# A change to a kernel

A Trainium2 kernel in raw Bass. Each change is traced through the code before it is run; then its result is given, and at the end why.

## The inputs

From the reference program:

~~~python
kernel_name = 'mk_decoder_preln_d1_seqx_r4_f80cf7'
~~~

The reference program's inputs, by name, type and shape:

~~~text
x: float32 [4, 512, 256]
ctx_1024: float32 [4, 512, 256]
L0_attn_w_qkv: float32 [256, 3072]
L0_attn_w_out: float32 [1024, 256]
L0_ffn_w_router: float32 [256, 8]
L0_ffn_w1: float32 [8, 256, 512]
L0_ffn_w3: float32 [8, 256, 512]
L0_ffn_w2: float32 [8, 512, 256]
L0_ffn_sw1: float32 [256, 512]
L0_ffn_sw3: float32 [256, 512]
L0_ffn_sw2: float32 [512, 256]
~~~

## The kernel

This version passes the check below. Parts that the changes do not touch are left out, as marked.

~~~python
from contextlib import ExitStack
import concourse.bass as bass
import concourse.mybir as mybir
from concourse.alu_op_type import AluOpType as ALU
F32 = mybir.dt.float32
BF16 = mybir.dt.bfloat16
U32 = mybir.dt.uint32
I32 = mybir.dt.int32
ACT = mybir.ActivationFunctionType
AXX = mybir.AxisListType.X
P = 128
B, S, D = 4, 512, 256
T = B * S
NT = T // P
QT = S // P
DC = D // P
H = 16
DH = 64
HP = H * DH // P
W = 64
KW = W + P
XD = D // H
XS = 6 * XD
HG = 4
NG = H // HG
NE = 8
F = 512
FC = F // P
TOP = 2
MT = (TOP * T + NE * (P - 1)) // P
assert MT % 2 == 1
SLOTS = MT * P
# ... lines 33 to 35 left out
RING = (4, 5, 7)
def decoder_layer(nc, x, ctx, w_qkv, w_out, w_router, w1, w3, w2, sw1, sw3, sw2, out):
    with ExitStack() as es:
        def sb(name, shape, dt=F32):
            return es.enter_context(nc.sbuf_tensor(name, shape, dt))
        def sem(name):
            return es.enter_context(nc.semaphore(name))
        ps = es.enter_context(nc.psum_tensor("ps", [P, 8, 512], F32))
        xs = sb("xs", [P, NT, D])
        xn = sb("xn", [P, NT, D])
        xnT = sb("xnT", [P, DC, T])
# ... lines 47 to 50 left out
        ident = sb("ident", [P, P])
        ident_b = sb("ident_b", [P, P], BF16)
        mask = sb("mask", [P, 2, KW], BF16)
        WREG = NE * DC * F
        region_a = sb("region_a", [P, 2 * WREG])
        region_b = sb("region_b", [P, 19200])
        def planner(region):
            at = [0]
# ... lines 59 to 71 left out
        wqkv = view(DC, 3, P)
        wo = view(D)
        qa = view(2, S)
        qb = view(2, S)
        kt = view(2, W + S)
        vv = view(2, QT, P)
        pr = region_a[:, 8192:8192 + 4096].rearrange("p (i t h k) -> p i t h k", i=2, t=QT, h=2)
        prT = view(2, QT, KW)
        oT = view(S)
        nmax = sb("nmax", [P, 2, 2 * QT])
# ... lines 82 to 84 left out
        cs = view(NT, D)
        qp = view(H, S, dt=BF16)
        kp = view(H, S, dt=BF16)
        vp = view(QT, H, 32)
        view_split = planner(region_b)
        view_split(3 * NT * D + 2048)
        part = view_split(2, 3, S, dt=BF16)
        rest = view_split(2, S)
        ex = view(2, HG, S)
        xoT = view(S)
        xnm = sb("xnm", [P, 2, HG, QT])
        xm2 = sb("xm2", [P, 2, 2, HG, QT], BF16)
        xmT = sb("xmT", [2 * HG, S], BF16)
        xr = sb("xr", [P, QT, HG])
        xo = sb("xo", [P, QT, HG, XD])
        view = planner(region_a)
        w1s = view(NE, DC * F)
        w3s = view(NE, DC * F)
        view = planner(region_b)
        w2s = view(NE, FC * D)
        wa = view(DC, F)
        wb = view(DC, F)
        wc = view(FC, D)
# ... lines 108 to 114 stand in the diff
        wr = sb("wr", [P, DC, NE])
        lmax = sb("lmax", [P, NT])
        lg = sb("lg", [P, NT, NE])
        top = sb("top", [P, NT, 8])
        tix = sb("tix", [P, NT, 8], U32)
        tixf = sb("tixf", [P, NT, TOP])
        gsum = sb("gsum", [P, NT])
        gate = sb("gate", [P, NT, TOP])
        iota8 = sb("iota8", [P, NE])
        iota_mt = sb("iota_mt", [1, MT])
        hot = sb("hot", [P, TOP, NT, NE])
        sel = sb("sel", [P, NT, NE])
        before = sb("before", [P, P])
# ... lines 128 to 133 left out
        slot_f = sb("slot_f", [P, TOP, NT])
        slot = sb("slot", [P, TOP, NT], U32)
# ... lines 136 to 138 left out
        zrow = sb("zrow", [P, D])
        xsort = nc.dram_tensor("xsort", (SLOTS, D), F32, kind="Internal").ap()
        ysort = nc.dram_tensor("ysort", (SLOTS, D), F32, kind="Internal").ap()
        scr_q = nc.dram_tensor("scr_q", (H, 3, XD, T), BF16, kind="Internal").ap()
        scr_k = nc.dram_tensor("scr_k", (H, 3, XD, T), BF16, kind="Internal").ap()
        x_loaded = [sem(f"x_loaded{b}") for b in range(B)]
        c_loaded = sem("c_loaded")
        stats_ready, mv_ready, var_ready, std_ready = sem("stats_ready"), sem("mv_ready"), sem("var_ready"), sem("std_ready")
        rstd_ready, xn_ready = sem("rstd_ready"), sem("xn_ready")
        turned, xnT_ready = sem("turned"), sem("xnT_ready")
        zeroed, consts_ready = sem("zeroed"), sem("consts_ready")
        hi_ready, rest1_ready, mid_ready, parts_ready = sem("hi_ready"), sem("rest1_ready"), sem("mid_ready"), sem("parts_ready")
        parts_stored = [sem("parts_stored0"), sem("parts_stored1")]
        wqkv_loaded, wo_loaded = sem("wqkv_loaded"), sem("wo_loaded")
        q_filled, k_filled, v_filled = sem("q_filled"), sem("k_filled"), sem("v_filled")
        q_ready, k_ready, v_ready = sem("q_ready"), sem("k_ready"), sem("v_ready")
        scores_filled, max_ready, exp_done = sem("scores_filled"), sem("max_ready"), sem("exp_done")
        rinv_ready, probs_ready = sem("rinv_ready"), sem("probs_ready")
        prT_filled, prT_ready = sem("prT_filled"), sem("prT_ready")
        oT_filled, oT_ready, y_filled = sem("oT_filled"), sem("oT_ready"), sem("y_filled")
        x1_ready = sem("x1_ready")
        split_loaded = [sem(f"split_loaded{g}") for g in range(NG)]
        vp_ready = sem("vp_ready")
        xs_filled = sem("xs_filled")
        nmax_ready, part1_ready, m2_ready = sem("nmax_ready"), sem("part1_ready"), sem("m2_ready")
        m2T_filled, m2T_ready, m_loaded = sem("m2T_filled"), sem("m2T_ready"), sem("m_loaded")
        st_filled, ex_ready, pv_done = sem("st_filled"), sem("ex_ready"), sem("pv_done")
        xoT_ready, xoN_filled, xr_ready, xo_ready, x2_ready = sem("xoT_ready"), sem("xoN_filled"), sem("xr_ready"), sem("xo_ready"), sem("x2_ready")
        wr_loaded, logits_filled, route = sem("wr_loaded"), sem("logits_filled"), sem("route")
        e_ready, exp_e_ready, counts_filled, sel_ready = sem("e_ready"), sem("exp_e_ready"), sem("counts_filled"), sem("sel_ready")
        owner_ready, slots_ready, xsort_zeroed, xsorted = sem("owner_ready"), sem("slots_ready"), sem("xsort_zeroed"), sem("xsorted")
        w13_loaded, w2_loaded, shared_loaded = sem("w13_loaded"), sem("w2_loaded"), sem("shared_loaded")
        h_filled, silu_ready, h_ready = sem("h_filled"), sem("silu_ready"), sem("h_ready")
        e_filled, e_added, x3_stored = sem("e_filled"), sem("e_added"), sem("x3_stored")
        rows_loaded = [sem("rows_loaded0"), sem("rows_loaded1")]
# ... lines 174 to 181 stand in the diff
        wqkv_in = w_qkv.rearrange("(c p) (s h n) -> c p s h n", p=P, s=3, h=HP)
        wo_in = w_out.rearrange("(h p) n -> h p n", p=P)
        w1_in, w3_in = (w.rearrange("e (c p) f -> e p c f", p=P) for w in (w1, w3))
        w2_in = w2.rearrange("e (c p) d -> p e c d", p=P)
        xsort_t, ysort_t = (r.rearrange("(j p) d -> j p d", p=P) for r in (xsort, ysort))
        sw1_in, sw3_in, sw2_in = (w.rearrange("(c p) f -> p c f", p=P) for w in (sw1, sw3, sw2))
        def ln_vector(dve, n, x_waits):
            for t in range(NT):
                for s, v in x_waits(t):
                    dve.wait_ge(s, v)
                nc.vector.bn_stats(stats[:, t, :], xs[:, t, :]).then_inc(stats_ready, 1)
            dve.wait_ge(stats_ready, NT * (n + 1))
            for t in range(NT):
                nc.vector.bn_aggr(mv[:, t, :], stats[:, t, :]).then_inc(mv_ready, 1)
            dve.wait_ge(mv_ready, NT * (n + 1))
            nc.vector.tensor_scalar(rstd[:, :], mv[:, :, 1], EPS, None, ALU.add).then_inc(var_ready, 1)
            dve.wait_ge(std_ready, n + 1)
            nc.vector.reciprocal(rstd[:, :], std[:, :]).then_inc(rstd_ready, 1)
            dve.wait_ge(rstd_ready, n + 1)
            for t in range(NT):
                nc.vector.tensor_scalar(xn[:, t, :], xs[:, t, :], mv[:, t, 0:1], rstd[:, t:t + 1],
                                        ALU.subtract, ALU.mult).then_inc(xn_ready, 1)
        def ln_scalar(act, n):
            act.wait_ge(var_ready, n + 1)
            nc.scalar.activation(std[:, :], rstd[:, :], ACT.Sqrt).then_inc(std_ready, 1)
        def turn(pe, src, b, c, bank, done):
# ... lines 208 to 230 stand in the diff
                step(2 * i + 2, 0, not last, i)
            two(0)
            with eng.Fori(1, MT // 2 - 1) as i:
                two(i)
            two(MT // 2 - 1, last=True)
        block = es.enter_context(nc.Block())
        @block.sync
        def _(sp):
            for b in range(B):
                sp.dma_start(xs[:, QT * b:QT * (b + 1), :], x_in[b]).then_inc(x_loaded[b], 16)
            for c in range(DC):
                sp.dma_start(wqkv[:, c, :, :], wqkv_in[c, :, :, 0, :]).then_inc(wqkv_loaded, 16)
            sp.dma_start(wo[:, :], wo_in[0]).then_inc(wo_loaded, 16)
            sp.dma_start(cs[:, :, :], c_in).then_inc(c_loaded, 16)
            def store_parts(scr, n0):
                for n in range(B * DC):
                    b, c = n // DC, n % DC
                    sp.wait_ge(parts_ready, n0 + n + 1)
                    for i in range(3):
                        sp.dma_start(scr[c * 8:(c + 1) * 8, i, :, b * S:(b + 1) * S], part[:, n % 2, i, :]).then_inc(parts_stored[n % 2], 16)
            sp.wait_ge(zeroed, 1)
# ... lines 252 to 263 stand in the diff
            def load_split(b, g):
                hs = slice(HG * g, HG * (g + 1))
                ts = bass.ds(b * S, S)
                for rows, parts, scr, dst in ((0, (0, 1, 2), scr_q, qp), (3 * XD, (0, 1), scr_q, qp), (5 * XD, (0,), scr_q, qp)):
                    n = XD * len(parts)
                    src = scr.rearrange("h i d t -> (i d) h t")[0:n, hs, ts]
                    sp.dma_start(dst[rows:rows + n, hs, :], src).then_inc(split_loaded[g], 16)
                for seg, i in enumerate((0, 0, 0, 1, 1, 2)):
                    src = scr_k[hs, i, :, ts].rearrange("h d t -> d h t")
                    sp.dma_start(kp[XD * seg:XD * (seg + 1), hs, :], src).then_inc(split_loaded[g], 16)
            def load_max(n, g):
                sp.wait_ge(m2T_ready, n + 1)
                for i in range(2):
                    sp.dma_start(qp[XS + i:XS + i + 1, HG * g:HG * (g + 1), :], xmT[HG * i:HG * (i + 1), :]).then_inc(m_loaded, 16)
            def load_w13(e, which):
                dst, src = ((w1s, w1_in), (w3s, w3_in))[which]
                sp.dma_start(dst[:, bass.ds(e, 1), :].rearrange("p e (c f) -> p (e c) f", c=DC), src[e]).then_inc(w13_loaded, 16)
# ... lines 281 to 283 left out
            with sp.Fori(0, B - 1) as b:
                for g in range(NG):
                    n = b * NG + g
                    load_max(n + 1, (g + 1) % NG)
                    sp.wait_ge(st_filled, 16 * (n + 1))
# ... lines 289 to 295 left out
            sp.dma_start(wr[:, :, :], w_router.rearrange("(c p) e -> p c e", p=P)).then_inc(wr_loaded, 16)
            sp.wait_ge(x2_ready, B * NG)
            for dst, src in ((wa, sw1_in), (wb, sw3_in), (wc, sw2_in)):
                sp.dma_start(dst, src).then_inc(shared_loaded, 16)
            for e in range(NE):
                sp.dma_start(w2s[:, e, :].rearrange("p (c d) -> p c d", c=FC), w2_in[:, e]).then_inc(w2_loaded, 16)
            def load_rows(j, par):
                sp.dma_start(xg[:, par, :], xsort_t[j]).then_inc(rows_loaded[par], 16)
            def store_rows(j, par):
                sp.wait_ge(yrow_ready, j + 1)
                sp.dma_start(ysort_t[j], yrow[:, par, :]).then_inc(y_stored[par], 16)
            sp.wait_ge(xsorted, 16 * TOP * NT)
            load_rows(0, 0)
            load_rows(1, 1)
            sp.wait_ge(rowsT_filled, 1)
            load_rows(2, 0)
            with sp.Fori(0, (MT - 3) // 2) as i:
                for k in range(2):
                    j = 2 * i + k
                    sp.wait_ge(rowsT_filled, j + 2)
                    load_rows(j + 3, (k + 1) % 2)
                    store_rows(j, k)
# ... lines 318 to 324 stand in the diff
        def _(pool):
            nc.gpsimd.memset(zrow[:], 0.0).then_inc(zeroed, 1)
            nc.gpsimd.memset(ident[:], 0.0).then_inc(zeroed, 1)
            nc.gpsimd.memset(mask[:], 0.0).then_inc(zeroed, 1)
            nc.gpsimd.iota(iota8[:], [[1, NE]], base=0, channel_multiplier=0,
                           allow_small_or_imprecise_dtypes=True).then_inc(consts_ready, 1)
            nc.gpsimd.memset(qa[:], 0.0).then_inc(consts_ready, 1)
            nc.gpsimd.memset(qb[:], 0.0).then_inc(consts_ready, 1)
            nc.gpsimd.memset(kt[:], 0.0).then_inc(consts_ready, 1)
            nc.gpsimd.memset(pr[:, :, :, :, 0:W], 0.0).then_inc(consts_ready, 1)
            nc.gpsimd.memset(vp[:], 0.0).then_inc(zeroed, 1)
            pool.wait_ge(zeroed, 4)
            nc.gpsimd.memset(kp[XS:XS + 2, :, :], 1.0).then_inc(consts_ready, 1)
            pool.wait_ge(consts_ready, 6)
            nc.gpsimd.memset(vp[:, :, :, XD:XD + 1], 1.0).then_inc(consts_ready, 1)
            nc.gpsimd.affine_select(out=ident[:], in_=ident[:], compare_op=ALU.not_equal, fill=1.0, base=0,
                                    pattern=[[-1, P]], channel_multiplier=1).then_inc(zeroed, 1)
            for v in range(2):
                nc.gpsimd.affine_select(out=mask[:, v, :], in_=mask[:, v, :], compare_op=ALU.is_ge, fill=MASKED,
                                        base=W, pattern=[[-1, KW]], channel_multiplier=1).then_inc(zeroed, 1)
            pool.wait_ge(zeroed, 7)
            nc.gpsimd.tensor_copy(ident_b[:], ident[:]).then_inc(consts_ready, 1)
            for v in range(2):
                nc.gpsimd.affine_select(out=mask[:, v, :], in_=mask[:, v, :], compare_op=ALU.is_ge, fill=MASKED,
                                        base=-1, pattern=[[1, KW]], channel_multiplier=-1).then_inc(zeroed, 1)
            pool.wait_ge(zeroed, 9)
            nc.gpsimd.memset(mask[:, 0, 0:W], MASKED).then_inc(consts_ready, 1)
# ... lines 352 to 358 left out
            nc.gpsimd.affine_select(out=before[:], in_=before[:], compare_op=ALU.is_gt, fill=0.0, base=0,
                                    pattern=[[1, P]], channel_multiplier=-1).then_inc(consts_ready, 1)
            with pool.Fori(0, HP) as hp:
                for b in range(B):
                    n = hp * B + b
                    pool.wait_ge(rinv_ready, n + 1)
                    for t in range(QT):
                        cur = pr[:, b % 2, t, :, W:]
                        inv = rinv[:, b % 2, 2 * t:2 * t + 2].unsqueeze(2).to_broadcast([P, 2, KW])
                        nc.gpsimd.tensor_tensor(cur, cur, inv, ALU.mult).then_inc(probs_ready, 1)
            pool.wait_ge(c_loaded, 16)
            def values(b):
                src = cs[:, bass.ds(b * QT, QT), :].rearrange("p t (h d) -> p t h d", h=H)
                for t in range(QT):
                    nc.gpsimd.tensor_copy(vp[:, t, :, 0:XD], src[:, t]).then_inc(vp_ready, 1)
            values(0)
            with pool.Fori(1, B) as b:
# ... lines 376 to 380 left out
            for t in range(NT):
                for i in range(TOP):
                    nc.gpsimd.indirect_dma_start(out=xsort, out_offset=bass.IndirectOffsetOnAxis(ap=slot[:, i, t:t + 1], axis=0),
                                                 in_=xn[:, t, :], in_offset=None).then_inc(xsorted, 16)
            pool.wait_ge(y_stored[0], 16 * ((MT + 1) // 2))
            pool.wait_ge(y_stored[1], 16 * (MT // 2))
# ... lines 387 to 396 stand in the diff
            for n in range(B * DC):
                b, c = n // DC, n % DC
                act.wait_ge(turned, n + 1)
                nc.scalar.activation(xnT[:, c, b * S:(b + 1) * S], ps[:, n, :], ACT.Copy).then_inc(xnT_ready, 1)
            def split_scalar(n0, turned0, scale):
                for n in range(B * DC):
                    act.wait_ge(turned, turned0 + n + 1)
                    if n0 + n >= 2:
                        act.wait_ge(parts_stored[n % 2], 48 * ((n0 + n) // 2))
                    nc.scalar.activation(part[:, n % 2, 0, :], ps[:, n, :], ACT.Copy, scale=scale).then_inc(hi_ready, 1)
                    act.wait_ge(rest1_ready, n0 + n + 1)
# ... lines 408 to 415 stand in the diff
                                             bias=nmax[:, b % 2, j:j + 1],
# ... lines 417 to 423 stand in the diff
                act.wait_ge(oT_filled, n + 1)
# ... lines 425 to 442 stand in the diff
                act.wait_ge(m2T_filled, n + 1)
                if not isinstance(n, int) or n >= 1:
                    act.wait_ge(m_loaded, 32 * n)
                nc.scalar.activation(xmT[:, :], ps[0:2 * HG, 7, 0:S // 2].bitcast(BF16), ACT.Copy).then_inc(m2T_ready, 1)
            copy_mT(0)
            def cross_group(n, more):
                for u in range(16):
# ... lines 450 to 454 left out
                    if u == 7 and more:
# ... lines 456 to 458 left out
            with act.Fori(0, B - 1) as b:
# ... lines 460 to 464 left out
            for n in range(B * DC):
                b, c = n // DC, n % DC
                act.wait_ge(turned, 3 * B * DC + n + 1)
                nc.scalar.activation(xnT[:, c, b * S:(b + 1) * S], ps[:, n, :], ACT.Copy).then_inc(xnT_ready, 1)
# ... lines 469 to 479 left out
            def copy_rowsT(j, par):
                act.wait_ge(rowsT_filled, j + 1)
                nc.scalar.activation(xgT[:, par, :, :].rearrange("p c t -> p (c t)"), ps[:, 4, 0:D], ACT.Copy).then_inc(rowsT_ready, 1)
# ... lines 483 to 485 left out
            def copy_y(j, par, i):
# ... lines 487 to 489 left out
                nc.scalar.activation(yrow[:, par, :], ps[:, 6 + par, 0:D], ACT.Copy).then_inc(yrow_ready, 1)
# ... lines 491 to 493 left out
            slot_steps(act, lambda j, par, more, i: (copy_rowsT(j + 1, 1 - par) if more else None, silu_rows(j, par), copy_y(j - 1, 1 - par, i)))
# ... lines 495 to 498 left out
        def _(dve):
            ln_vector(dve, 0, lambda t: [(x_loaded[t // QT], 16)])
            def split_vector(n0, scale):
                for n in range(B * DC):
                    dve.wait_ge(hi_ready, n0 + n + 1)
                    nc.vector.scalar_tensor_tensor(rest[:, n % 2, :], ps[:, n, :], scale, part[:, n % 2, 0, :],
                                                   ALU.mult, ALU.subtract).then_inc(rest1_ready, 1)
                    dve.wait_ge(mid_ready, n0 + n + 1)
# ... lines 507 to 559 stand in the diff
                    h, q2 = u // 2, u % 2
                    dve.wait_ge(xs_filled, 8 * n + u + 1)
                    nc.vector.tensor_reduce(xnm[:, par, h, 2 * q2:2 * q2 + 2], ps[:, 2 * (u % 2):2 * (u % 2) + 2, :], AXX,
                                            ALU.max, negate=True).then_inc(nmax_ready, 1)
            def cross_split_max(n, par):
                dve.wait_ge(nmax_ready, 8 * n + 8)
# ... lines 566 to 569 left out
            def cross_add(n, b, g):
# ... lines 571 to 574 left out
                nc.vector.tensor_tensor(xo[:, :, :, :], sums[:, :, :, 0:XD],
                                        xr[:, :, :].unsqueeze(3).to_broadcast([P, QT, HG, XD]), ALU.mult).then_inc(xo_ready, 1)
                dve.wait_ge(xo_ready, n + 1)
                part_x = xs[:, bass.ds(b * QT, QT), g * HG * XD:(g + 1) * HG * XD]
                nc.vector.tensor_tensor(part_x, part_x, xo[:, :, :, :].rearrange("p t h d -> p t (h d)"),
                                        ALU.add).then_inc(x2_ready, 1)
# ... lines 581 to 583 left out
            def cross_group(n, b, g, more):
                if more:
# ... lines 586 to 606 left out
            for t in range(NT):
                last = nc.vector.max(top[:, t, :], lg[:, t, :])
            then(last)
            for t in range(NT):
                last = nc.vector.max_index(tix[:, t, :], top[:, t, :], lg[:, t, :])
            then(last)
            then(nc.vector.tensor_copy(tixf[:, :, :], tix[:, :, 0:TOP]))
            for i in range(TOP):
                last = nc.vector.tensor_tensor(hot[:, i, :, :], iota8[:, :].unsqueeze(1).to_broadcast([P, NT, NE]),
# ... lines 616 to 641 left out
            then(nc.vector.tensor_tensor(slot_e[:, :, :], slot_e[:, :, :], tiles_f[:, :].unsqueeze(1).to_broadcast([P, NT, NE]), ALU.add))
            for i in range(TOP):
                last = nc.vector.tensor_tensor(hot[:, i, :, :], hot[:, i, :, :], slot_e[:, :, :], ALU.mult)
            then(last)
            then(nc.vector.tensor_reduce(slot_f[:, :, :], hot[:, :, :, :], AXX, ALU.add))
            nc.vector.tensor_copy(slot[:, :, :], slot_f[:, :, :]).then_inc(slots_ready, 1)
            then(nc.vector.tensor_tensor(owner_e[:, :, :], iota_mt[:, :].unsqueeze(2).to_broadcast([1, MT, NE - 1]),
                                         ends[0:1, 1, 4:3 + NE].unsqueeze(1).to_broadcast([1, MT, NE - 1]), ALU.is_ge))
            then(nc.vector.tensor_reduce(owner_f[:, :], owner_e[:, :, :], AXX, ALU.add))
            nc.vector.tensor_copy(owner[:, :], owner_f[:, :]).then_inc(owner_ready, 1)
            def add_shared(b):
                for i in range(2):
                    dve.wait_ge(e_filled, 2 * b + i + 1)
                    two = xs[:, QT * b + 2 * i:QT * b + 2 * i + 2, :].rearrange("p t d -> p (t d)")
                    nc.vector.tensor_tensor(two, two, ps[:, 4 + 2 * (b % 2) + i, :], ALU.add).then_inc(e_added, 1)
# ... lines 657 to 660 left out
            def hid_rows(j, par):
                dve.wait_ge(g_ready, j + 1)
                nc.vector.tensor_tensor(hid[:, par, :], gs[:, par, :], ps[:, 2 * par + 1, :], ALU.mult).then_inc(hid_ready, 1)
            def copy_hidT(j, par):
                dve.wait_ge(hidT_filled, j + 1)
                nc.vector.tensor_copy(hidT[:, par, :, :].rearrange("p m t -> p (m t)"), ps[:, 5, :]).then_inc(hidT_ready, 1)
            hid_rows(0, 0)
            slot_steps(dve, lambda j, par, more, i: (copy_hidT(j - 1, 1 - par), hid_rows(j, par)))
            copy_hidT(MT - 1, (MT - 1) % 2)
# ... lines 670 to 683 stand in the diff
            for n in range(B * DC):
                b, c = n // DC, n % DC
                pe.wait_ge(xn_ready, QT * (b + 1))
                turn(pe, xn, b, c, n, turned)
            pe.wait_ge(c_loaded, 16)
# ... lines 689 to 720 stand in the diff
                        q = (qa, qb)[h][:, b % 2, t * P:(t + 1) * P]
# ... lines 722 to 771 stand in the diff
                turn(pe, xn, b, c, n, turned)
            def cross_scores(n, g, u):
                h, q2 = u // 2, u % 2
                hh = HG * g + h
                if u >= 2 or not isinstance(n, int) or n > 0:
                    pe.wait_ge(nmax_ready, 8 * n + u - 1)
                for j in range(2):
                    mm = nc.tensor.matmul(ps[:, 2 * (u % 2) + j, :], qp[0:XS, hh, (2 * q2 + j) * P:(2 * q2 + j + 1) * P],
                                          kp[0:XS, hh, :], start=True, stop=True)
                mm.then_inc(xs_filled, 1)
            def turn_max(n, par, left=0):
                pe.wait_ge(m2_ready, n + 1)
                if left:
                    pe.wait_ge(x2_ready, left)
                for t in range(QT):
                    o = ps[0:2 * HG, 7, t * P // 2:(t + 1) * P // 2].bitcast(BF16)
                    src = xm2[:, par, :, :, t].rearrange("p i h -> p (i h)")
                    mm = nc.tensor.transpose(o, src, ident_b[:])
                mm.then_inc(m2T_filled, 1)
            def cross_exp_scores(n, g, u):
# ... lines 792 to 794 left out
                mm = nc.tensor.matmul(ps[:, 4 + u % 2, :], kp[0:XS + 2, HG * g + h, k * P:(k + 1) * P], qp[0:XS + 2, HG * g + h, :],
                                      start=True, stop=True)
                mm.then_inc(st_filled, 1)
            def cross_values(n, g, k):
                pe.wait_ge(ex_ready, 16 * n + 4 * k + 4)
                for h in range(HG):
                    mm = nc.tensor.matmul(ps[32 * h:32 * h + 32, 6, :], vp[:, k, HG * g + h, :], ex[:, k % 2, h, :],
# ... lines 802 to 809 left out
            def cross_group(n, b, g, more, more_max):
# ... lines 811 to 829 left out
                for t in range(QT):
                    mm = nc.tensor.transpose(ps[:, 7, t * P:(t + 1) * P], xoT[:, t * P:(t + 1) * P], ident[:])
# ... lines 832 to 843 left out
            for t in range(NT):
                for c in range(DC):
                    mm = nc.tensor.matmul(ps[:, 7, t * NE:(t + 1) * NE], xnT[:, c, t * P:(t + 1) * P], wr[:, c, :],
                                          start=(c == 0), stop=(c == DC - 1))
            mm.then_inc(logits_filled, 1)
            def shared_hidden(b):
                for m in range(FC):
# ... lines 851 to 853 left out
                    for w, bank in ((wa, 2 * (m % 2)), (wb, 2 * (m % 2) + 1)):
                        for c in range(DC):
                            mm = nc.tensor.matmul(ps[:, bank, :], w[:, c, m * P:(m + 1) * P], xnT[:, c, b * S:(b + 1) * S],
                                                  start=(c == 0), stop=(c == DC - 1))
                    mm.then_inc(h_filled, 1)
            def shared_out(b):
# ... lines 860 to 862 left out
                for i in range(2):
                    for j in range(2):
                        t = 2 * i + j
                        for m in range(FC):
                            mm = nc.tensor.matmul(ps[:, 4 + 2 * (b % 2) + i, j * D:(j + 1) * D], ht[:, b % 2, m, t * P:(t + 1) * P],
# ... lines 868 to 881 left out
            def turn_rows(j, par, loads):
                pe.wait_ge(rows_loaded[par], 16 * loads)
                for c in range(DC):
                    mm = nc.tensor.transpose(ps[:, 4, c * P:(c + 1) * P], xg[:, par, c * P:(c + 1) * P], ident[:])
                mm.then_inc(rowsT_filled, 1)
            def rows_hidden(j, par):
                e = pe.value_load(owner[0:1, bass.ds(j, 1)], min_val=0, max_val=NE - 1)
                pe.wait_ge(rowsT_ready, j + 1)
                for w, bank in ((w1s, 2 * par), (w3s, 2 * par + 1)):
                    we = w[:, bass.ds(e, 1), :].rearrange("p e (c f) -> p (e c) f", c=DC)
                    for c in range(DC):
                        mm = nc.tensor.matmul(ps[:, bank, :], xgT[:, par, c, :], we[:, c, :], start=(c == 0), stop=(c == DC - 1))
                mm.then_inc(g13_filled, 1)
            def turn_hid(j, par):
                pe.wait_ge(hid_ready, j + 1)
                for m in range(FC):
                    mm = nc.tensor.transpose(ps[:, 5, m * P:(m + 1) * P], hid[:, par, m * P:(m + 1) * P], ident[:])
                mm.then_inc(hidT_filled, 1)
            def rows_out(j, par):
# ... lines 901 to 903 left out
                for m in range(FC):
                    mm = nc.tensor.matmul(ps[:, 6 + par, 0:D], hidT[:, par, m, :], we[:, m, :], start=(m == 0), stop=(m == FC - 1))
# ... lines 906 to 948 left out
~~~

## The check

Each version is built for the chip and then run in the instruction-level simulator with its race detector on. The run must end, and the outputs must be finite and agree with the reference within bounds. A version can fail by a data race, a semaphore race, a deadlock, NaN or inf, wrong values, a read of memory that it has not written, or a refusal by the build. The simulator fills memory that was never written with NaN and refuses most reads of bytes that still belong to an earlier tile.

## Change 1, to the kernel above

~~~diff
--- before.py
+++ after.py
@@ -108,7 +108,8 @@
         gt = view(2, S)
         ht = view(2, FC, S)
         xg, xgT = xn[:, 0:2, :], xn[:, 2:4, :].rearrange("p i (c t) -> p i c t", c=DC)
-        yrow, yg = xn[:, 4:6, :], xn[:, 6:10, :]
+        yrow = xn[:, 4:6, :]
+        yg = region_a[:, 0:TOP * NT * D].rearrange("p (n d) -> p n d", d=D)
         gs = gt
         hid = ht[:, 0, 0:2, :]
         hidT = ht[:, 0, 2:4, :].rearrange("p i (m t) -> p i m t", m=FC)
@@ -174,8 +175,8 @@
         rowsT_filled, rowsT_ready, g13_filled, g_ready = sem("rowsT_filled"), sem("rowsT_ready"), sem("g13_filled"), sem("g_ready")
         hid_ready, hidT_filled, hidT_ready, yrow_filled, yrow_ready = sem("hid_ready"), sem("hidT_filled"), sem("hidT_ready"), sem("yrow_filled"), sem("yrow_ready")
         y_stored = [sem("y_stored0"), sem("y_stored1")]
-        y_gathered = [sem(f"y_gathered{i}") for i in range(4)]
-        combined = sem("combined")
+        y_gathered = [sem(f"y_gathered{t}") for t in range(NT)]
+        combined0, combined = sem("combined0"), sem("combined")
         x_in = x.rearrange("b (t p) d -> b p t d", p=P)
         c_in = ctx.rearrange("b (t p) d -> p (b t) d", p=P)
         y_out = out.rearrange("b (t p) d -> b p t d", p=P)
@@ -208,23 +209,17 @@
             for t in range(QT):
                 mm = nc.tensor.transpose(ps[:, bank, t * P:(t + 1) * P], src[:, QT * b + t, c * P:(c + 1) * P], ident[:])
             mm.then_inc(done, 1)
-        order = []
-        for b in range(B):
-            if b >= 1:
-                order += [("pT", b - 1, t) for t in range(QT)] + [("y", b - 1, i) for i in range(2)]
-            order += [(s, (b + 1) % B, 0) for s in "qkv"]
-        order += [("pT", B - 1, t) for t in range(QT)] + [("y", B - 1, i) for i in range(2)]
-        bank_of = {use: RING[n % 3] for n, use in enumerate(order)}
-        def bank_left(use, hp, last):
-            at = order.index(use)
-            if last and order[at - 3][0] in "qkv" and order[at - 3][1] == 0:
-                at -= 3
-            if at < 3:
-                return [(x1_ready, 1 + 2 * B * hp), (v_ready, B * hp + 1)]
-            name, b, i = order[at - 3]
-            n = (hp + 1) * B if name in "qkv" and b == 0 else hp * B + b
-            return {"q": [(q_ready, 2 * n + 2)], "k": [(k_ready, n + 1)], "v": [(v_ready, n + 1)],
-                    "pT": [(prT_ready, 7 * n + 2 * i + 1)], "y": [(x1_ready, 2 * n + i + 2)]}[name]
+        def pair_steps(eng, step, finish):
+            def pair(hp, first=False, last=False):
+                for b in range(B):
+                    step(hp, b, not (first and b == 0), not (last and b == B - 1))
+            pair(0, first=True)
+            with eng.Fori(1, HP - 1) as hp:
+                pair(hp)
+            pair(HP - 1, last=True)
+            finish(HP * B - 1, B - 1)
+        BANK = {("pT", 0): 4, ("pT", 1): 5, ("pT", 2): 7, ("pT", 3): 4, ("q", 0): 5, ("k", 0): 7,
+                ("y", 0): 4, ("v", 0): 5, ("y", 1): 7}
         def slot_steps(eng, step):
             def two(i, last=False):
                 step(2 * i + 1, 1, True, i)
@@ -252,12 +247,14 @@
             sp.dma_start(xsort.rearrange("(j p) d -> p j d", p=P),
                          zrow[:, :].unsqueeze(1).to_broadcast([P, MT, D])).then_inc(xsort_zeroed, 16)
             store_parts(scr_k, 0)
-            with sp.Fori(0, HP - 1) as hp:
-                sp.wait_ge(v_filled, hp * B + B)
+            def next_pair(hp):
+                sp.wait_ge(v_filled, hp * B)
                 for c in range(DC):
-                    sp.dma_start(wqkv[:, c, :, :], wqkv_in[c, :, :, hp + 1, :]).then_inc(wqkv_loaded, 16)
-                sp.wait_ge(y_filled, hp * 2 * B + 2 * B)
-                sp.dma_start(wo[:, :], wo_in[hp + 1]).then_inc(wo_loaded, 16)
+                    sp.dma_start(wqkv[:, c, :, :], wqkv_in[c, :, :, hp, :]).then_inc(wqkv_loaded, 16)
+                sp.wait_ge(y_filled, hp * 2 * B)
+                sp.dma_start(wo[:, :], wo_in[hp]).then_inc(wo_loaded, 16)
+            with sp.Fori(1, HP) as hp:
+                next_pair(hp)
             store_parts(scr_q, B * DC)
             for i in range(2):
                 sp.wait_ge(parts_stored[i], 16 * 3 * B * DC)
@@ -318,7 +315,7 @@
             for j in range(MT - 3, MT):
                 store_rows(j, j % 2)
             for b in range(B):
-                sp.wait_ge(combined, 2 * QT * (b + 1))
+                sp.wait_ge(combined, QT * (b + 1))
                 sp.dma_start(y_out[b], xs[:, QT * b:QT * (b + 1), :]).then_inc(x3_stored, 16)
             sp.wait_ge(x3_stored, 16 * B)
         @block.gpsimd
@@ -387,10 +384,8 @@
             for t in range(NT):
                 for i in range(TOP):
                     n = TOP * t + i
-                    if n >= 4:
-                        pool.wait_ge(combined, n - 3)
-                    nc.gpsimd.indirect_dma_start(out=yg[:, n % 4, :], out_offset=None, in_=ysort,
-                                                 in_offset=bass.IndirectOffsetOnAxis(ap=slot[:, i, t:t + 1], axis=0)).then_inc(y_gathered[n % 4], 16)
+                    nc.gpsimd.indirect_dma_start(out=yg[:, n, :], out_offset=None, in_=ysort,
+                                                 in_offset=bass.IndirectOffsetOnAxis(ap=slot[:, i, t:t + 1], axis=0)).then_inc(y_gathered[t], 16)
         @block.scalar
         def _(act):
             ln_scalar(act, 0)
@@ -408,8 +403,9 @@
                     nc.scalar.activation(part[:, n % 2, 1, :], rest[:, n % 2, :], ACT.Copy).then_inc(mid_ready, 1)
             split_scalar(0, B * DC, 1.0)
             def exp_scores(n, b):
-                act.wait_ge(max_ready, n + 1)
                 for t in range(QT):
+                    if t % 2 == 0:
+                        act.wait_ge(max_ready, 2 * n + t // 2 + 1)
                     for h in range(2):
                         j = 2 * t + h
                         nc.scalar.activation(pr[:, b % 2, t, h, W:], ps[:, t, h * KW:(h + 1) * KW], ACT.Exp,
@@ -417,7 +413,7 @@
                                              accum_out=rsum[:, b % 2, j:j + 1]).then_inc(exp_done, 1)
             def copy_q(n, b):
                 act.wait_ge(q_filled, n + 1)
-                bank = bank_of["q", b, 0]
+                bank = BANK["q", 0]
                 nc.scalar.activation(qa[0:DH, b % 2, :], ps[0:DH, bank, :], ACT.Copy, scale=DH ** -0.5).then_inc(q_ready, 1)
                 nc.scalar.activation(qb[DH:P, b % 2, :], ps[DH:P, bank, :], ACT.Copy, scale=DH ** -0.5).then_inc(q_ready, 1)
             def copy_oT(n):
@@ -425,18 +421,14 @@
                 nc.scalar.activation(oT[:, :], ps[:, 6, :], ACT.Copy).then_inc(oT_ready, 1)
             act.wait_ge(consts_ready, 9)
             copy_q(0, 0)
-            def head_pair(hp, last):
-                n0 = hp * B
-                for b in range(B):
-                    exp_scores(n0 + b, b)
-                    if b >= 1:
-                        copy_oT(n0 + b - 1)
-                    if b < B - 1 or not last:
-                        copy_q(n0 + b + 1, (b + 1) % B)
-                copy_oT(n0 + B - 1)
-            with act.Fori(0, HP - 1) as hp:
-                head_pair(hp, False)
-            head_pair(HP - 1, True)
+            def pair_step(hp, b, prior, more):
+                n = hp * B + b
+                if more:
+                    copy_q(n + 1, (b + 1) % B)
+                if prior:
+                    copy_oT(n - 1)
+                exp_scores(n, b)
+            pair_steps(act, pair_step, lambda n, b: copy_oT(n))
             ln_scalar(act, 1)
             split_scalar(B * DC, 2 * B * DC, XD ** -0.5)
             def copy_mT(n):
@@ -507,53 +499,58 @@
                     nc.vector.tensor_tensor(part[:, n % 2, 2, :], rest[:, n % 2, :], part[:, n % 2, 1, :],
                                             ALU.subtract).then_inc(parts_ready, 1)
             split_vector(0, 1.0)
-            def copy_kv(n, b):
-                for filled, ready, name in ((k_filled, k_ready, "k"), (v_filled, v_ready, "v")):
-                    dve.wait_ge(filled, n + 1)
-                    dst = kt[:, b % 2, W:] if name == "k" else vv[:, b % 2, :, :].rearrange("p t n -> p (t n)")
-                    nc.vector.tensor_copy(dst, ps[:, bank_of[name, b, 0], :]).then_inc(ready, 1)
+            def copy_k(n, b):
+                dve.wait_ge(k_filled, n + 1)
+                nc.vector.tensor_copy(kt[:, b % 2, W:], ps[:, BANK["k", 0], :]).then_inc(k_ready, 1)
+            def copy_v(n, b):
+                dve.wait_ge(v_filled, n + 1)
+                nc.vector.tensor_copy(vv[:, b % 2, :, :].rearrange("p t n -> p (t n)"),
+                                      ps[:, BANK["v", 0], :]).then_inc(v_ready, 1)
             def maxima(n, b):
-                dve.wait_ge(scores_filled, QT * (n + 1))
-                s = ps[:, 0:QT, 0:2 * KW].rearrange("p t (h k) -> p t h k", h=2)
-                nc.vector.tensor_reduce(nmax[:, b % 2, :].rearrange("p (t h) -> p t h", h=2), s, AXX, ALU.max,
-                                        negate=True).then_inc(max_ready, 1)
+                for i in range(2):
+                    dve.wait_ge(scores_filled, QT * n + 2 * i + 2)
+                    s = ps[:, 2 * i:2 * i + 2, 0:2 * KW].rearrange("p t (h k) -> p t h k", h=2)
+                    nc.vector.tensor_reduce(nmax[:, b % 2, 4 * i:4 * i + 4].rearrange("p (t h) -> p t h", h=2), s, AXX, ALU.max,
+                                            negate=True).then_inc(max_ready, 1)
             def inverse_sums(n, b):
                 dve.wait_ge(exp_done, 2 * QT * (n + 1))
                 nc.vector.reciprocal(rinv[:, b % 2, :], rsum[:, b % 2, :]).then_inc(rinv_ready, 1)
-            def copy_prT(n, b):
+            def copy_prT(n, t):
+                src = ps[:, BANK["pT", t], :].rearrange("p (h k q) -> p h k q", h=2, k=2)
+                dve.wait_ge(prT_filled, QT * n + t + 1)
+                if t >= 1:
+                    nc.vector.tensor_copy(prT[:, :, t - 1, P:KW], src[:, :, 0, 0:W]).then_inc(prT_ready, 1)
+                nc.vector.tensor_copy(prT[:, :, t, 0:P], src[:, :, 1, :]).then_inc(prT_ready, 1)
+            def add_y(n, b, i):
+                tiles = xs[:, QT * b + 2 * i:QT * b + 2 * i + 2, :].rearrange("p t d -> p (t d)")
+                dve.wait_ge(y_filled, 2 * n + i + 1)
+                nc.vector.tensor_tensor(tiles, tiles, ps[:, BANK["y", i], :], ALU.add).then_inc(x1_ready, 1)
+            dve.wait_ge(consts_ready, 9)
+            copy_k(0, 0)
+            copy_v(0, 0)
+            def pair_step(hp, b, prior, more):
+                n, pb, nb = hp * B + b, (b - 1) % B, (b + 1) % B
+                if prior:
+                    for t in range(QT - 1):
+                        copy_prT(n - 1, t)
+                    copy_prT(n - 1, QT - 1)
+                maxima(n, b)
+                if more:
+                    copy_k(n + 1, nb)
+                if prior:
+                    add_y(n - 1, pb, 0)
+                if more:
+                    copy_v(n + 1, nb)
+                inverse_sums(n, b)
+                if prior:
+                    add_y(n - 1, pb, 1)
+            def pair_finish(n, b):
                 for t in range(QT):
-                    src = ps[:, bank_of["pT", b, t], :].rearrange("p (h k q) -> p h k q", h=2, k=2)
-                    dve.wait_ge(prT_filled, QT * n + t + 1)
-                    if t >= 1:
-                        nc.vector.tensor_copy(prT[:, :, t - 1, P:KW], src[:, :, 0, 0:W]).then_inc(prT_ready, 1)
-                    nc.vector.tensor_copy(prT[:, :, t, 0:P], src[:, :, 1, :]).then_inc(prT_ready, 1)
-            def add_y(n, b):
+                    copy_prT(n, t)
                 for i in range(2):
-                    tiles = xs[:, QT * b + 2 * i:QT * b + 2 * i + 2, :].rearrange("p t d -> p (t d)")
-                    dve.wait_ge(y_filled, 2 * n + i + 1)
-                    nc.vector.tensor_tensor(tiles, tiles, ps[:, bank_of["y", b, i], :], ALU.add).then_inc(x1_ready, 1)
-            dve.wait_ge(consts_ready, 9)
-            nc.vector.sem_inc(x1_ready, 1)
-            copy_kv(0, 0)
-            def head_pair(hp, last):
-                n0 = hp * B
-                for b in range(B):
-                    maxima(n0 + b, b)
-                    if b >= 1:
-                        copy_prT(n0 + b - 1, b - 1)
-                    if b < 1:
-                        copy_kv(n0 + b + 1, (b + 1) % B)
-                    inverse_sums(n0 + b, b)
-                    if b >= 1:
-                        add_y(n0 + b - 1, b - 1)
-                        if b < B - 1 or not last:
-                            copy_kv(n0 + b + 1, (b + 1) % B)
-                copy_prT(n0 + B - 1, B - 1)
-                add_y(n0 + B - 1, B - 1)
-            with dve.Fori(0, HP - 1) as hp:
-                head_pair(hp, False)
-            head_pair(HP - 1, True)
-            ln_vector(dve, 1, lambda t: [(x1_ready, 1 + 2 * HP * B)] if t == 0 else [])
+                    add_y(n, b, i)
+            pair_steps(dve, pair_step, pair_finish)
+            ln_vector(dve, 1, lambda t: [(x1_ready, 2 * HP * B)] if t == 0 else [])
             split_vector(B * DC, XD ** -0.5)
             def cross_max(n, par):
                 for u in range(8):
@@ -670,14 +667,15 @@
             for b in range(SHARED_FIRST, B):
                 hidden(b)
                 add_shared(b)
+            dve.wait_ge(e_added, 2 * B)
             for t in range(NT):
-                for i in range(TOP):
-                    n = TOP * t + i
-                    dve.wait_ge(y_gathered[n % 4], 16 * (n // 4 + 1))
-                    if i:
-                        dve.wait_ge(combined, n)
-                    nc.vector.scalar_tensor_tensor(xs[:, t, :], yg[:, n % 4, :], gate[:, t, i:i + 1], xs[:, t, :],
-                                                   ALU.mult, ALU.add).then_inc(combined, 1)
+                dve.wait_ge(y_gathered[t], 16 * TOP)
+                nc.vector.scalar_tensor_tensor(xs[:, t, :], yg[:, TOP * t, :], gate[:, t, 0:1], xs[:, t, :],
+                                               ALU.mult, ALU.add).then_inc(combined0, 1)
+            for t in range(NT):
+                dve.wait_ge(combined0, t + 1)
+                nc.vector.scalar_tensor_tensor(xs[:, t, :], yg[:, TOP * t + 1, :], gate[:, t, 1:2], xs[:, t, :],
+                                               ALU.mult, ALU.add).then_inc(combined, 1)
         @block.tensor
         def _(pe):
             pe.wait_ge(zeroed, 7)
@@ -689,32 +687,35 @@
             for n in range(B * DC):
                 pe.wait_ge(xnT_ready, n + 1)
                 turn(pe, cs, n // DC, n % DC, n, turned)
-            def await_bank(use, hp, last):
-                for s, v in bank_left(use, hp, last):
-                    pe.wait_ge(s, v)
-                return ps[:, bank_of[use], :]
-            def project(b, hp, last, first=False):
-                if first:
-                    pe.wait_ge(parts_ready, B * DC)
-                pe.wait_ge(wqkv_loaded, 32 * (hp + (b == 0 and not first)) + 32)
-                for s, filled in ((0, q_filled), (1, k_filled), (2, v_filled)):
-                    use = ("qkv"[s], b, 0)
-                    o = ps[:, bank_of[use], :] if first else await_bank(use, hp, last)
-                    if s < 2:
-                        for c in range(DC):
-                            mm = nc.tensor.matmul(o, wqkv[:, c, s, :], xnT[:, c, b * S:(b + 1) * S], start=(c == 0), stop=(c == DC - 1))
-                    else:
-                        for t in range(QT):
-                            for c in range(DC):
-                                k0 = b * S + t * P
-                                mm = nc.tensor.matmul(o[:, t * P:(t + 1) * P], xnT[:, c, k0:k0 + P], wqkv[:, c, 2, :],
-                                                      start=(c == 0), stop=(c == DC - 1))
-                    mm.then_inc(filled, 1)
-            def scores(n, b):
+            left = {}
+            def use_bank(use, n, tells):
+                bank = BANK[use]
+                if bank in left:
+                    s, step, count, m = left[bank]
+                    pe.wait_ge(s, (n + (m - now[0])) * step + count)
+                s, step, count, ahead = tells
+                left[bank] = (s, step, count, now[0] + ahead)
+                return ps[:, bank, :]
+            now = [0]
+            def project_qk(s, b, n):
+                name, filled, ready, each = (("q", q_filled, q_ready, 2), ("k", k_filled, k_ready, 1))[s]
+                o = use_bank((name, 0), n, (ready, each, each, 1))
+                for c in range(DC):
+                    mm = nc.tensor.matmul(o, wqkv[:, c, s, :], xnT[:, c, b * S:(b + 1) * S], start=(c == 0), stop=(c == DC - 1))
+                mm.then_inc(filled, 1)
+            def project_v(b, n):
+                o = use_bank(("v", 0), n, (v_ready, 1, 1, 1))
+                for t in range(QT):
+                    for c in range(DC):
+                        k0 = b * S + t * P
+                        mm = nc.tensor.matmul(o[:, t * P:(t + 1) * P], xnT[:, c, k0:k0 + P], wqkv[:, c, 2, :],
+                                              start=(c == 0), stop=(c == DC - 1))
+                mm.then_inc(v_filled, 1)
+            def scores(n, b, prior):
                 pe.wait_ge(q_ready, 2 * n + 2)
                 pe.wait_ge(k_ready, n + 1)
                 for t in range(QT):
-                    if b >= 1:
+                    if prior:
                         pe.wait_ge(exp_done, 2 * QT * (n - 1) + 2 * t + 2)
                     for h in range(2):
                         o = ps[:, t, h * KW:(h + 1) * KW]
@@ -722,50 +723,69 @@
                         nc.tensor.matmul(o, ident_b[:], mask[:, min(t, 1), :], start=True, stop=False)
                         mm = nc.tensor.matmul(o, q, kt[:, b % 2, t * P:t * P + KW], start=False, stop=True)
                     mm.then_inc(scores_filled, 1)
-            def attend(n, b, hp, last):
-                for t in range(QT):
-                    use = ("pT", b, t)
-                    pe.wait_ge(probs_ready, QT * n + t + 1)
-                    bank = await_bank(use, hp, last)
-                    for h in range(2):
-                        for k in ((1,) if t == 0 else (0, 1)):
-                            o = bank[:, (2 * h + k) * P:(2 * h + k + 1) * P]
-                            mm = nc.tensor.transpose(o, pr[:, b % 2, t, h, k * P:(k + 1) * P], ident[:])
-                    mm.then_inc(prT_filled, 1)
-                pe.wait_ge(prT_ready, 7 * n + 7)
-                pe.wait_ge(v_ready, n + 1)
+            def turn_probs(n, b, t):
+                pe.wait_ge(probs_ready, QT * (n - 1) + t + 1)
+                o = use_bank(("pT", t), n, (prT_ready, 7, 2 * t + 1, -1))
+                for h in range(2):
+                    for k in ((1,) if t == 0 else (0, 1)):
+                        mm = nc.tensor.transpose(o[:, (2 * h + k) * P:(2 * h + k + 1) * P], pr[:, b % 2, t, h, k * P:(k + 1) * P], ident[:])
+                mm.then_inc(prT_filled, 1)
+            def attend(n, b):
+                pe.wait_ge(prT_ready, 7 * n)
+                pe.wait_ge(v_ready, n)
                 for t in range(QT):
                     w = KW if t < QT - 1 else P
                     for h in range(2):
                         mm = nc.tensor.matmul(ps[h * DH:(h + 1) * DH, 6, t * P:t * P + w], vv[:, b % 2, t, h * DH:(h + 1) * DH],
                                               prT[:, h, t, 0:w], start=(t == 0), stop=(t == QT - 1), skip_group_check=True)
                 mm.then_inc(oT_filled, 1)
-            def project_out(n, b, hp, last):
-                pe.wait_ge(oT_ready, n + 1)
-                pe.wait_ge(wo_loaded, 16 * hp + 16)
+            def project_out(n, b, i):
+                pe.wait_ge(oT_ready, n)
+                o = use_bank(("y", i), n, (x1_ready, 2, i + 1, -1))
+                for j in range(2):
+                    t = 2 * i + j
+                    mm = nc.tensor.matmul(o[:, j * D:(j + 1) * D], oT[:, t * P:(t + 1) * P], wo[:, :], start=True, stop=True)
+                mm.then_inc(y_filled, 1)
+            pe.wait_ge(consts_ready, 9)
+            pe.wait_ge(parts_ready, B * DC)
+            pe.wait_ge(wqkv_loaded, 32)
+            now[0] = -1
+            for s in range(2):
+                project_qk(s, 0, -1)
+            project_v(0, -1)
+            def pair_step(hp, b, prior, more):
+                n, pb, nb = hp * B + b, (b - 1) % B, (b + 1) % B
+                now[0] += 1
+                if prior:
+                    for t in range(QT - 1):
+                        turn_probs(n, pb, t)
+                scores(n, b, prior)
+                if prior:
+                    turn_probs(n, pb, QT - 1)
+                if more:
+                    if nb == 0:
+                        pe.wait_ge(wqkv_loaded, 32 * (hp + 1) + 32)
+                    project_qk(0, nb, n)
+                if prior:
+                    attend(n, pb)
+                if more:
+                    project_qk(1, nb, n)
+                if prior:
+                    if pb == 0:
+                        pe.wait_ge(wo_loaded, 16 * hp + 16)
+                    project_out(n, pb, 0)
+                if more:
+                    project_v(nb, n)
+                if prior:
+                    project_out(n, pb, 1)
+            def pair_finish(n, b):
+                now[0] += 1
+                for t in range(QT):
+                    turn_probs(n + 1, b, t)
+                attend(n + 1, b)
                 for i in range(2):
-                    bank = await_bank(("y", b, i), hp, last)
-                    for j in range(2):
-                        t = 2 * i + j
-                        mm = nc.tensor.matmul(bank[:, j * D:(j + 1) * D], oT[:, t * P:(t + 1) * P], wo[:, :],
-                                              start=True, stop=True)
-                    mm.then_inc(y_filled, 1)
-            pe.wait_ge(consts_ready, 9)
-            project(0, 0, False, first=True)
-            def head_pair(hp, last):
-                n0 = hp * B
-                for b in range(B):
-                    scores(n0 + b, b)
-                    if b >= 1:
-                        attend(n0 + b - 1, b - 1, hp, last)
-                        project_out(n0 + b - 1, b - 1, hp, last)
-                    if b < B - 1 or not last:
-                        project((b + 1) % B, hp, last)
-                attend(n0 + B - 1, B - 1, hp, last)
-                project_out(n0 + B - 1, B - 1, hp, last)
-            with pe.Fori(0, HP - 1) as hp:
-                head_pair(hp, False)
-            head_pair(HP - 1, True)
+                    project_out(n + 1, b, i)
+            pair_steps(pe, pair_step, pair_finish)
             for n in range(B * DC):
                 b, c = n // DC, n % DC
                 pe.wait_ge(xn_ready, NT + QT * (b + 1))
~~~

### Trace

1. The diff, in order.
 - `yg` moves from `xn[:, 6:10, :]` to `region_a[:, 0:TOP * NT * D]`. `y_gathered` grows from 4 semaphores to NT = 16, and `combined0` is added.
 - `order`, `bank_of` and `bank_left` give way to `pair_steps` and a fixed `BANK` table over PSUM banks 4, 5 and 7.
 - SP: the weight reload becomes `next_pair(hp)` for hp 1..7, and the output waits become `QT * (b + 1)`.
 - Pool: 32 gathers run without a `combined` wait.
 - ACT: `max_ready` counts two per batch, and the order becomes `copy_q`, `copy_oT`, `exp_scores`.
 - DVE: `copy_kv` is split, `maxima` is halved, and the step is reordered. `sem_inc(x1_ready, 1)` goes, and the combine becomes two passes.
 - PE: `use_bank` derives waits from `left` and `now`; the step is interleaved.

2. `yg` space. TOP*NT*D = 2*16*256 = 8192 floats, and `w1s` has NE*DC*F = 8*2*512 = 8192 at the front of `region_a`. Can a gather overwrite w1 while PE still reads it? Pool waits `y_stored[0]` at 16*20 and `y_stored[1]` at 16*19, with MT = 39. `store_rows(38)` waits `yrow_ready` 39, which follows ACT's copy of `rows_out(38)`, and PE issues that after `rows_hidden(38)`. The Trainium skill's TensorE page says matmuls complete in program order. Every read of `w1s` therefore precedes the gathers. `w3s` starts at 8192 and is untouched. The allocation does not grow.

3. Gathers and counts. `y_gathered[t]` gets two DMAs of 16, and the only wait is 16*TOP = 32, the full total. The skill's DMA page warns that intermediate values on a shared semaphore prove nothing; this wait takes none. Each `yg[:, n, :]` is written once, so dropping the reuse wait leaves no overwrite. The 32 scatters already queue unthrottled in the same shape. The 13 extra semaphores bring the total to about 111.

4. Combine. Pass one waits `e_added` 8 and `y_gathered[t]`, reads `yg[:, 2t]` with gate 0, and increments `combined0`. Pass two waits `combined0` t+1 before rereading `xs[:, t]`, and uses `yg[:, 2t+1]`, covered by the same 32. `e_added` rises by 2 per batch in `add_shared`; some calls are left out, and its `e_filled` index `2 * b + i + 1` fits one call per batch, 8 in all. SP waits `combined` 4, 8, 12, 16, and pass two gives 16 increments in t order. These agree.

5. `use_bank`, start. With n = -1, now = -1: q (bank 5) leaves (q_ready, 2, 2, m 0), k (bank 7) leaves (k_ready, 1, 1, 0), and v on bank 5 waits q_ready (-1+1)*2+2 = 2. The first uses have no `left`, but `parts_ready` 8 covers the earlier readers of all banks.
 Step 0: q waits v_ready 1, k waits k_ready 1, v waits q_ready (0+1)*2+2 = 4. All name the preceding reader.

6. Step 1 (n = 1, now = 1). pT0 is the first on bank 4. pT1 on 5 waits v_ready 2; pT2 on 7 waits k_ready 2. pT3 on 4 waits prT_ready 0*7+1 = 1. q on 5 waits prT_ready 3; k on 7 waits 5; y0 on 4 waits 7. v on 5 waits q_ready (1+1)*2+2 = 6; y1 on 7 waits k_ready 3. DVE increments `prT_ready` 1, 2, 2, 2, reaching 1, 3, 5, 7, as needed.
 Step 2: pT0 waits x1_ready (2-2)*2+1 = 1, and pT2 waits x1_ready 2. With the initial `sem_inc` gone, add_y of batch 0 gives exactly 1 and 2.

7. The Python state crosses `Fori`: is a wait right on a second trip? `m - now[0]` is a relative distance, and n carries `hp * B + b`. Each body ends with the same bank users as the first pair's b = 3, so trip 2 sees the same distances. In the last step (n = 31) there is no q, k or v; y1 waits prT_ready 30*7+5. In the finish (n+1 = 32), pT1 on bank 5 waits prT_ready (32-2)*7+3, batch 30's pT1 copy; pT0 and pT2 wait x1_ready 61 and 62. These are correct.

8. Banks 0 to 3. `scores(n)` waits exp_done 8*(n-1)+2t+2. Has DVE's `maxima` left the bank? ACT's exp at t = 0 waited max_ready 2(n-1)+1 (banks 0, 1), and at t = 2 waited 2(n-1)+2 (banks 2, 3). The wait covers both readers. `nmax[0:4]` serves j = 0..3, and the second half serves j = 4..7.

9. SBUF double buffers under the new order.
 - `copy_q(n+1)` rewrites the qa/qb half read by `scores(n-1)`; `q_filled` n+2 comes after `scores(n)`. `copy_k` closes likewise.
 - `copy_v(n+1)` rewrites the vv half read by `attend(n-1)`. PE issues `attend` before `project_v` in step n, so `v_filled` closes it.
 - `exp_scores(n)` rewrites the `pr` half of n-2, whose four transposes sit in PE step n-1, before `scores(n)`. The chain through `scores_filled` and `max_ready` closes it.
 - `inverse_sums(n)` rewrites `rinv` read by Pool for n-2; DVE has already passed `prT_filled` for n-1, which rests on `probs_ready` for n-1. Pool waits no cross-core read here: each core multiplies its own partitions.
 - `prT` of n-2 was read by `attend` in step n-1, before the transposes of step n.
 - `oT` is rewritten after `oT_filled` n, later than `project_out` of step n-1. Bank 6 is rewritten after that step's `oT_ready`.

10. Does the new order deadlock? In step n, PE needs probabilities of n-1, which need rinv of n-1 from DVE's previous step; DVE computes it before waiting for add_y 1 of n-2. DVE copies pT0..pT3 first; pT3 comes after `scores(n)`, whose exp_done belongs to the previous ACT step. DVE then takes maxima, k, y0, v. PE supplies q, attend, k, y0, v, y1. ACT copies q and oT before exp, and neither needs exp(n). y1 waits k_ready, which DVE gives before waiting for y0. `inverse_sums(n)` needs exp(n), by then free, and add_y 1 follows. Step 0 runs without a prior batch: PE's v waits q_ready 4, given by ACT's first action. No cycle.

11. Weight reload. For hp = 1, SP waits v_filled 4, reached in step (0, 2); PE waits wqkv_loaded 64 in step (0, 3), and SP supplies it. `wo` waits y_filled 8, reached in step (1, 0) with old weights; PE asks wo_loaded 32 in step (1, 1). For hp = 7: v_filled 28, wqkv_loaded 256, y_filled 56, wo_loaded 128, the same placement.

12. Tail. `ln_vector` waits x1_ready 2*8*4 = 64, exactly the increments of add_y. No other printed line waits on `x1_ready`; left-out lines were declared untouched. ACT's finish copies oT of 31, giving oT_ready 32 for PE's last `project_out`. DVE's finish has the matching seven copies and two additions. The next turns into banks 0..7 follow `xn_ready`, hence all attention readers.

13. Legality: DVE reads at most one PSUM tensor in each copy or addition, and Pool touches only SBUF and DRAM. The combine's operands start at partition 0.

14. No fault remains. The riskiest new access is the gather into the bytes of `w1s`, closed by `pool.wait_ge(y_stored[0], 16 * ((MT + 1) // 2))` and its partner; next is `left` carried through the loop, closed by relative distances. The forecast is that the version passes; what is left unseen is mainly the calls of `add_shared`.

Verdict before the run: it passes the check (chance of passing: 89 in 100).

### Result

The version passed the check.

## Why change 1 passed

A near version failed with a semaphore race:

~~~text
SemaphoreRace: DVE (I-2940) waits for semaphore $193 y_gathered0 >= 32, which can be met by Pool (I-679) (incremented it to 16), Pool (I-682) (incremented it to 32) and also by Pool (I-751) (incremented it to 112), Pool (I-754) (incremented it to 128): on hardware the wait may pass after either.
~~~

From that version to this one:

~~~diff
--- before.py
+++ after.py
@@ -176,5 +176,5 @@
         hid_ready, hidT_filled, hidT_ready, yrow_filled, yrow_ready = sem("hid_ready"), sem("hidT_filled"), sem("hidT_ready"), sem("yrow_filled"), sem("yrow_ready")
         y_stored = [sem("y_stored0"), sem("y_stored1")]
-        y_gathered = [sem(f"y_gathered{i}") for i in range(4)]
+        y_gathered = [sem(f"y_gathered{t}") for t in range(NT)]
         combined0, combined = sem("combined0"), sem("combined")
         x_in = x.rearrange("b (t p) d -> b p t d", p=P)
@@ -386,5 +386,5 @@
                     n = TOP * t + i
                     nc.gpsimd.indirect_dma_start(out=yg[:, n, :], out_offset=None, in_=ysort,
-                                                 in_offset=bass.IndirectOffsetOnAxis(ap=slot[:, i, t:t + 1], axis=0)).then_inc(y_gathered[t % 4], 16)
+                                                 in_offset=bass.IndirectOffsetOnAxis(ap=slot[:, i, t:t + 1], axis=0)).then_inc(y_gathered[t], 16)
         @block.scalar
         def _(act):
@@ -668,6 +668,7 @@
                 hidden(b)
                 add_shared(b)
+            dve.wait_ge(e_added, 2 * B)
             for t in range(NT):
-                dve.wait_ge(y_gathered[t % 4], 16 * TOP * (t // 4 + 1))
+                dve.wait_ge(y_gathered[t], 16 * TOP)
                 nc.vector.scalar_tensor_tensor(xs[:, t, :], yg[:, TOP * t, :], gate[:, t, 0:1], xs[:, t, :],
                                                ALU.mult, ALU.add).then_inc(combined0, 1)
~~~

The easiest place to break was the gather counting. The passing kernel let four semaphores serve 32 gathers because `pool.wait_ge(combined, n - 3)` held gather n until gather n-4, the previous user of its semaphore, had been consumed. The change removes that wait, so many gathers may be in flight.

The near version still used `y_gathered[t % 4]`, so `y_gathered0` took eight gathers, 128 in all. Its first wait, 32, could be met by increments from any of them. The message names increments to 16 and 32, and also to 112 and 128. The deciding rule comes from the message, and the Trainium skill's DMA page agrees: two DMAs in flight on one semaphore can satisfy an intermediate count before the intended one has landed.

This version has one semaphore per tile: `.then_inc(y_gathered[t], 16)` twice, then `dve.wait_ge(y_gathered[t], 16 * TOP)`. 32 is the full total, so both gathers must have landed.

The same diff adds `dve.wait_ge(e_added, 2 * B)`. Pass one no longer waits on `combined` between tiles, so this likely orders the last `add_shared` writes of `xs` before its reads. The message does not name that, and the wait's absence alone was not run.

On a chip. No chip run of this version is shown, and a pass in the simulator leaves that open.

The trace in hindsight. The forecast was right. Step 3 decided it: two gathers per semaphore and "the only wait is 16*TOP = 32, the full total", exactly where the near version failed.

Step 12 is false where it says "No other printed line waits on `x1_ready`": `use_bank` registers `(x1_ready, 2, i + 1, -1)`, and PE waits on it, at 61 and 62 in the finish, as step 7 itself found. Those values remain right.

Steps 2 (the planner's offsets) and 4 (calls of `add_shared`) rested partly on left-out lines. The pass settles for the simulator that `e_added` reaches 8 and that the carried `left` waits work.

To carry over. When a change removes the wait that throttles DMAs sharing a semaphore, check that each remaining wait counts every DMA on it whose increment is ordered neither after that wait nor after the increments that the wait counts; otherwise give each group its own semaphore.
